# A change to a kernel

A Trainium2 kernel in raw Bass. Each change is traced through the code before it is run; then its result is given, and at the end why.

## The inputs

From the reference program:

~~~python
kernel_name = 'mk_seq_postln_d1_jaxref_r8_c8509b'
_drawn_inputs = setup_inputs
def setup_inputs(seed: int=0):
    np.random.seed(seed)
    _w = jnp.asarray
    def _L0_attn_setup():
        import jax, jax.numpy as jnp
        import numpy as np
        B, T, D, H = (2, 256, 128, 16)
        HD = D // H
        key = jax.random.key(seed)
        ks = jax.random.split(key, 9)
        w = lambda k, shp: jax.random.normal(k, shp, jnp.float32) * 0.02
        return {'x': jax.random.normal(ks[0], (B, T, D), jnp.float32), 'Wq': w(ks[1], (D, D)), 'bq': jnp.zeros((D,), jnp.float32), 'Wk': w(ks[2], (D, D)), 'bk': jnp.zeros((D,), jnp.float32), 'Wv': w(ks[3], (D, D)), 'bv': jnp.zeros((D,), jnp.float32), 'Wo': w(ks[4], (D, D)), 'bo': jnp.zeros((D,), jnp.float32), 'Wqs': w(ks[5], (3, HD)), 'bqs': jnp.zeros((3,), jnp.float32), 'Wks': w(ks[6], (3, HD)), 'bks': jnp.zeros((3,), jnp.float32), 'Wvs': w(ks[7], (3, HD)), 'bvs': jnp.zeros((3,), jnp.float32), 'temp': jnp.float32(1.0)}
    _L0_attn_in = _L0_attn_setup()
    def _L0_ffn_setup():
        import jax, jax.numpy as jnp
        import numpy as np
        HIDDEN = 128
        INTER = 512
        key = jax.random.key(seed)
        k1, k2, k3, k4, k5 = jax.random.split(key, 5)
        hidden_states = jax.random.normal(k1, (4, 256, HIDDEN), dtype=jnp.float32)
        W1 = jax.random.normal(k2, (HIDDEN, INTER), dtype=jnp.float32) * (1.0 / np.sqrt(HIDDEN))
        b1 = jax.random.normal(k3, (INTER,), dtype=jnp.float32) * 0.02
        W2 = jax.random.normal(k4, (INTER, HIDDEN), dtype=jnp.float32) * (1.0 / np.sqrt(INTER))
        b2 = jax.random.normal(k5, (HIDDEN,), dtype=jnp.float32) * 0.02
        return {'hidden_states': hidden_states, 'W1': W1, 'b1': b1, 'W2': W2, 'b2': b2}
    _L0_ffn_in = _L0_ffn_setup()
    _d = {'L0_attn_x': _L0_attn_in['x'], 'L0_attn_Wq': _L0_attn_in['Wq'], 'L0_attn_bq': _L0_attn_in['bq'], 'L0_attn_Wk': _L0_attn_in['Wk'], 'L0_attn_bk': _L0_attn_in['bk'], 'L0_attn_Wv': _L0_attn_in['Wv'], 'L0_attn_bv': _L0_attn_in['bv'], 'L0_attn_Wo': _L0_attn_in['Wo'], 'L0_attn_bo': _L0_attn_in['bo'], 'L0_attn_Wqs': _L0_attn_in['Wqs'], 'L0_attn_bqs': _L0_attn_in['bqs'], 'L0_attn_Wks': _L0_attn_in['Wks'], 'L0_attn_bks': _L0_attn_in['bks'], 'L0_attn_Wvs': _L0_attn_in['Wvs'], 'L0_attn_bvs': _L0_attn_in['bvs'], 'L0_attn_temp': _L0_attn_in['temp'], 'L0_ffn_W1': _L0_ffn_in['W1'], 'L0_ffn_b1': _L0_ffn_in['b1'], 'L0_ffn_W2': _L0_ffn_in['W2'], 'L0_ffn_b2': _L0_ffn_in['b2']}
    _x0 = _d['L0_attn_x']
    _d['L0_attn_x'] = jax.random.normal(jax.random.fold_in(jax.random.key(seed), 1), (4, 1024, 128), dtype=_x0.dtype)
    del _x0
    return _d
def setup_inputs(seed=0):
    import zlib
    import numpy as np
    out = dict(_drawn_inputs(seed))
    spreads = {'L0_attn_bq': (0.0, 0.8),
     'L0_attn_bk': (0.0, 0.8),
     'L0_attn_bv': (0.0, 0.387),
     'L0_attn_bo': (0.0, 0.1),
     'L0_attn_bqs': (0.0, 0.8),
     'L0_attn_bks': (0.0, 0.8),
     'L0_attn_bvs': (0.0, 0.8)}
    factors = {'L0_attn_Wq': 8.0,
     'L0_attn_Wk': 8.0,
     'L0_attn_Wv': 8.0,
     'L0_attn_Wqs': 8.0,
     'L0_attn_Wks': 8.0,
     'L0_attn_Wvs': 8.0,
     'L0_ffn_b1': 5.084,
     'L0_ffn_b2': 3.42}
    for name, (base, spread) in spreads.items():
        noise = np.random.default_rng([zlib.crc32(name.encode()), seed]).standard_normal(out[name].shape)
        drawn = base * np.exp(spread * noise) if base else spread * noise
        out[name] = jnp.asarray(drawn.astype(out[name].dtype))
    for name, factor in factors.items():
        out[name] = (out[name] * factor).astype(out[name].dtype)
    return out
~~~

## The kernel

This version passes the check below. Parts that the changes do not touch are left out, as marked.

~~~python
from contextlib import ExitStack
import numpy as np
import concourse.bass as bass
from concourse import mybir
F32 = mybir.dt.float32
BF16 = mybir.dt.bfloat16
ACT = mybir.ActivationFunctionType
ALU = mybir.AluOpType
AX_X = mybir.AxisListType.X
BATCH, TOK, D, H = 4, 1024, 128, 16
HD = D // H
INTER = 512
P = 128
HALF = TOK // 2
TILES = TOK // P
HT = HALF // P
GROUPS = 4
GH = H // GROUPS
UNITS = 2 * GROUPS
FC = INTER // P
KM = 6 * HD
KB = KM + 3
KS = KB + 3
WARMING = 16
C3 = 3 * H
CR = 64 + C3
VW = 32
EPS = 1e-5
ROWJ = ("max_rows", "norm", "wo", "ffn2", "v", "bd")
TWO_ONES = float(np.array([0x3F803F80], np.uint32).view(np.float32)[0])
SCORE_RING, ROW_RING = 3, 2
_W = {}
_at = 0
for _name, _width in (
    ("ident", P), ("wqT", P), ("wkT", P), ("wk", P), ("wv", P), ("selAC", CR), ("selBD", CR), ("cols", 16),
    ("wvT", P), ("wqs", P), ("bqs", H), ("bv_row", P), ("woT", P), ("bo_row", P), ("b2_row", P),
    ("w1", INTER), ("w2", INTER)):
    _W[_name] = (_at, _width)
    _at += _width
W_COLS = _at
W_FIRST = _W["wvT"][0]
COL = {"bq": 0, "bk": 1, "bv": 2, "bksAC": 3, "bvsBD": 4, "temp": 5, "sign": 6, "b1": 7}
COUNTS = {
    "weights": {"score": 1},
    "x_load": {"x": 16},
    "xT": {"score": 1},
    "ac": {"score": 1},
    "bd": {"row": 1},
    "q": {"score": 1},
    "k": {"score": 1},
    "kbias": {"score": 1},
    "v": {"row": 1},
    "split": {"split": 1, "pool_step": 3},
    "split_first": {"split": 1, "dve_step": 3},
    "store_kb": {"kb_stored": 16},
    "stage_v": {"staged": 1},
    "max_split": {"max_split": 1, "dve_step": 3},
    "max_rows": {"row": 1, "max_stored": 16},
    "resid": {"resid": 16, "resid_bo": 1},
    "norm": {"row": 1, "dve_step": 1},
    "warm": {},
    "oT": {"score": 1},
    "wo": {"row": 1},
    "stats1": {"dve_step": 1, "ln_stats": 1, "pool_step": 2, "ln1": 1, "x1_b2": 1},
    "x1T": {"score": 1},
    "ffn1": {"score": 1},
    "ffn2": {"row": 1},
    "stats2": {"dve_step": 1, "ln_stats": 1, "pool_step": 2, "out": 1, "out_stored": 16},
}
NAMES = ("score", "row", "pv", "saved", "x", "split", "stored0", "stored1", "stored2", "stored3", "kb_stored", "loaded0", "loaded1", "loaded2", "loaded3",
         "staged", "max_split", "max_stored", "shift0", "shift1", "resid", "resid_bo", "ln_stats", "ln1", "x1_b2", "out",
         "out_stored", "dve_step", "pool_step")
LOAD_DMAS, LOAD_KB_DMAS, SHIFT_DMAS, STORE_DMAS = 4, 2, 2, 6
LEAD = 12
def counts_of(job):
    kind, i = job[0], job[1]
    if kind == "store":
        return {f"stored{i}": 16 * STORE_DMAS}
    if kind == "load":
        return {f"loaded{i % GROUPS}": 16 * LOAD_DMAS}
    if kind == "load_kb":
        return {f"loaded{i % GROUPS}": 16 * LOAD_KB_DMAS}
    if kind == "max_rows":
        return COUNTS[kind] | {f"shift{i % 2}": 16 * SHIFT_DMAS}
    return COUNTS[kind]
def tail_jobs(half):
    jobs = {(0, 0): [("resid", half)], (0, 6): [("oT", half)], (0, 7): [("wo", half)], (1, 0): [("stats1", half)],
            (1, 3): [("x1T", half)], (3, 0): [("ffn2", half)], (3, 1): [("stats2", half)]}
    for t in range(HT):
        jobs[(0, t)] = jobs.get((0, t), []) + [("norm", (half, t))]
    for c, at in enumerate(((1, 4), (1, 5), (2, 4), (2, 5))):
        jobs[at] = [("ffn1", (half, c))]
    return jobs
PROJECT = {(0, 0): [("x_load", 0)], (0, 4): [("xT", 0)], (0, 5): [("xT", 1)], (1, 1): [("q", 0)], (1, 2): [("q", 1)],
           (1, 3): [("split", 0)], (1, 6): [("ac", 0)], (1, 7): [("bd", 0)], (2, 1): [("ac", 1)], (2, 2): [("bd", 1)],
           (2, 3): [("k", 0)], (2, 6): [("k", 1)], (2, 7): [("split", 1), ("kbias", 0)], (3, 4): [("kbias", 1)],
           (3, 5): [("split", 2)], (3, 6): [("v", 0)],
           (4, 6): [("store", 0), ("store_kb", 0)], (4, 7): [("store", 1)], (5, 2): [("store", 2)], (5, 3): [("store", 3)]}
PROJECT_FIRST = [("xT", 0), ("xT", 1), ("q", 0), ("q", 1), ("split_first", (0, None)), ("ac", 0), ("ac", 1), ("bd", 0),
                 ("bd", 1), ("k", 0), ("k", 1), ("kbias", 0), ("kbias", 1), ("split_first", (1, 0)),
                 ("split_first", (1, 1)), ("split_first", (2, None)), ("store", 0), ("store_kb", 0), ("load", 0),
                 ("load_kb", 0), ("store", 1), ("load", 1), ("load_kb", 1), ("store", 2), ("load", 2), ("load_kb", 2),
                 ("store", 3), ("load", 3), ("load_kb", 3), ("v", 0), ("stage_v", 0), ("stage_v", 1), ("stage_v", 2),
                 ("stage_v", 3)]
class Step:
    def __init__(self, exp=None, maxima=(), pv=None, finished=None, jobs=()):
        self.exp, self.maxima, self.pv, self.finished, self.jobs = exp, list(maxima), pv, finished, list(jobs)
def max_tiles(step):
    return [(step // TILES, n // GH, n % GH) for n in (2 * (step % TILES), 2 * (step % TILES) + 1)]
def batch_steps(project_next, tail_before):
    steps = []
    for u in range(UNITS):
        for s in range(TILES):
            jobs = []
            if s == 4 and (u + 1 < UNITS or project_next):
                jobs.append(("max_split", u + 1))
            if s == 5 and (u + 1 < UNITS or project_next):
                jobs.append(("max_rows", u + 1))
            if tail_before and (u, s) == (0, 1):
                jobs += [("load", -1), ("load_kb", -1), ("stage_v", -1)]
            if tail_before:
                jobs += tail_jobs(1).get((u, s), [])
            jobs += tail_jobs(0).get((u - GROUPS, s), [])
            if project_next:
                jobs += PROJECT.get((u, s), [])
                if u > GROUPS and s == 1:
                    jobs += [("load", u - GROUPS - 1), ("load_kb", u - GROUPS - 1), ("stage_v", u - GROUPS - 1)]
            ahead = u * TILES + s + LEAD
            maxima = max_tiles(ahead) if ahead < UNITS * TILES or project_next else []
            any_before = tail_before or (u, s) != (0, 0)
            pv = divmod(u * TILES + s - 1, TILES) if any_before else None
            steps.append(Step((u, s), maxima, pv, u - 1 if s == 0 and any_before else None, jobs))
    if not project_next:
        steps.append(Step(None, [], (UNITS - 1, TILES - 1), UNITS - 1))
    return steps
def opening_steps():
    steps = [Step(jobs=[("weights", 0), ("x_load", 0)] + PROJECT_FIRST)]
    for step in range(LEAD):
        chain = [("max_split", 0), ("max_rows", 0)] if step == TILES else []
        steps.append(Step(maxima=max_tiles(step), jobs=chain))
    steps[-1].jobs.append(("warm", 0))
    return steps
def closing_steps():
    return [Step(jobs=j) for _, j in sorted(tail_jobs(1).items())]
class Segment:
    def __init__(self, steps):
        self.steps = steps
        self.total = dict.fromkeys(NAMES, 0)
        self.number = {}
        for n, step in enumerate(steps):
            if step.exp:
                for hh in range(GH):
                    self._count("score", ("exp", step.exp, hh))
            for tile in step.maxima:
                self._count("row", ("max", tile))
            if step.pv:
                self._count("pv", step.pv)
            if step.finished is not None:
                self._count("saved", step.finished)
            for job in step.jobs:
                for name, by in counts_of(job).items():
                    self._count(name, job, by)
    def _count(self, name, key, by=1):
        self.total[name] += by
        self.number[name, key] = self.total[name]
    def after(self, name, key):
        return self.base[name] + self.number.get((name, key), 0)
def build(nc, x, w, out):
    opening = Segment(opening_steps())
    first = Segment(batch_steps(True, False))
    middle = Segment(batch_steps(True, True))
    last = Segment(batch_steps(False, True))
    closing = Segment(closing_steps())
    loops = BATCH - 2
    def start_of(segment, i=0):
        before = {opening: [], first: [opening], middle: [opening, first], last: [opening, first] + [middle] * loops,
                  closing: [opening, first] + [middle] * loops + [last]}[segment]
        base = {n: sum(s.total[n] for s in before) for n in NAMES}
        if segment is middle:
            base = {n: i * middle.total[n] + base[n] if middle.total[n] else base[n] for n in NAMES}
        segment.base = base
        segment.opening, segment.closing = segment is opening, segment is closing
        segment.batch = {opening: -1, first: 0, middle: i + 1, last: BATCH - 1, closing: BATCH}[segment]
    def program(eng, emit):
        for segment in (opening, first):
            start_of(segment)
            emit(segment)
        with eng.Fori(0, loops) as i:
            start_of(middle, i)
            emit(middle)
        for segment in (last, closing):
            start_of(segment)
            emit(segment)
    def wait(eng, sem, count):
        if not isinstance(count, int) or count > 0:
            eng.wait_ge(sem, count)
    def last_of_group(i):
        return (GROUPS + i if i >= 0 else -1, TILES - 1)
    def alone(eng):
        eng.nop(nofuse=True)
    with ExitStack() as ctx:
        def sb(name, shape, dt):
            return ctx.enter_context(nc.sbuf_tensor(name, shape, dt))
        wt = sb("wt", [P, W_COLS], F32)
# ... lines 205 to 242 left out
        row_bank = [ctx.enter_context(nc.psum_tensor(f"row_bank{i}", [P, TOK], F32)) for i in range(ROW_RING)]
        score_bank = [ctx.enter_context(nc.psum_tensor(f"score_bank{i}", [P, HALF], F32)) for i in range(SCORE_RING)]
        pv_bank = ctx.enter_context(nc.psum_tensor("pv_bank", [P, HALF], F32))
        stacked = [nc.dram_tensor(f"stacked_{n}", (P, 6, TOK), BF16, kind="Internal").ap() for n in "qk"]
        stacked_kb = nc.dram_tensor("stacked_kb", (H, 3, TOK), BF16, kind="Internal").ap()
        stacked_max = nc.dram_tensor("stacked_max", (2, GH * 3 * HT, P), BF16, kind="Internal").ap()
        S = {n: ctx.enter_context(nc.semaphore(n)) for n in
# ... lines 250 to 253 left out
              "shift1_loaded", "resid_loaded", "resid_biased", "ln_stats", "rstd_ready", "ln1_done", "x1_biased", "out_ready", "out_stored",
              "dve_step", "pool_step")}
        group_stored = [S[f"group{g}_stored"] for g in range(GROUPS)]
        group_loaded = [S[f"group{g}_loaded"] for g in range(GROUPS)]
        shift_loaded = [S["shift0_loaded"], S["shift1_loaded"]]
        def W(name, a=0, n=None, rows=slice(0, P)):
            at, width = _W[name]
            return wt[rows, at + a:at + (width if n is None else a + n)]
        def col(name, i=0, rows=slice(0, P)):
            return W("cols", COL[name] + i, 1, rows)
        def half_of(t, h):
            return t[:, h * HALF:(h + 1) * HALF]
        def by_tile(bank):
            return bank.rearrange("p (t d) -> p t d", d=D)
        def head_rows(hh):
            return 64 * (hh % 2), hh // 2
        block = ctx.enter_context(nc.Block())
        @block.tensor
        def _(pe):
            def emit(seg):
                def score_slot(key):
                    n = seg.number["score", key] - 1
                    wait(pe, S["score_read"], seg.base["score"] + max(n - SCORE_RING + 1, 0))
                    return score_bank[n % SCORE_RING]
                def row_slot(key):
                    n = seg.number["row", key] - 1
                    wait(pe, S["row_read"], seg.base["row"] + max(n - ROW_RING + 1, 0))
                    return row_bank[n % ROW_RING]
                def scores(u, c, hh):
                    r, pair = head_rows(hh)
                    qh, g = divmod(u, GROUPS)
                    bank = score_slot(("exp", (u, c), hh))
                    rows = slice(r, r + KS)
                    nc.tensor.matmul(bank[:], k_op[rows, 2 * g + pair, c * P:(c + 1) * P],
                                     q_op[rows, 2 * g + pair, qh * HALF:(qh + 1) * HALF],
                                     start=True, stop=True).then_inc(S["score_filled"], 1)
                def max_pass(tiles):
                    for tile in tiles:
                        unit, t, hh = tile
                        r, pair = head_rows(hh)
                        qh, g = divmod(unit % UNITS, GROUPS)
                        if t == 0 and hh == 0:
                            wait(pe, group_loaded[g], seg.after(f"loaded{g}", ("load_kb", g)) if unit >= UNITS
                                 or unit < 2 else seg.after(f"loaded{g}", ("load_kb", g - GROUPS)))
                        bank = row_slot(("max", tile))
                        q0 = qh * HALF + t * P
                        for kh in range(2):
                            mm = nc.tensor.matmul(half_of(bank, kh), q_op[r:r + KB, 2 * g + pair, q0:q0 + P],
                                                  half_of(k_op[r:r + KB, 2 * g + pair], kh), start=True, stop=True)
                            if kh:
                                mm.then_inc(S["row_filled"], 1)
                            yield
                def values(u, c):
                    g = u % GROUPS
                    wait(pe, S["score_read"], seg.after("score", ("exp", (u, c), GH - 1)))
                    if c == 0:
                        wait(pe, S["attn_saved"], seg.after("saved", u - 1))
                        if u < GROUPS:
                            wait(pe, S["values_staged"], seg.after("staged", ("stage_v", u - GROUPS)))
                    for hh in range(GH):
                        mm = nc.tensor.matmul(pv_bank[VW * hh:VW * (hh + 1), :], v_cur[:, c, GH * g + hh, :],
                                              probs[:, c % 2, hh, :], start=(c == 0), stop=(c == TILES - 1))
                    mm.then_inc(S["pv_done"], 1)
                def job(kind, i):
                    if kind == "weights":
                        pe.wait_ge(S["w_first"], 16)
                        bank = score_slot((kind, i))
                        for n, (a, s, b) in enumerate((("wk", "selAC", "bk"), ("wv", "selBD", "bv"))):
                            nc.tensor.matmul(bank[:, n * CR:(n + 1) * CR], W(a), W(s), start=True, stop=True)
                            mm = nc.tensor.matmul(bank[0:CR, 2 * CR + n:2 * CR + n + 1], W(s), col(b),
                                                  start=True, stop=True)
                        mm.then_inc(S["score_filled"], 1)
                    elif kind == "xT":
                        wait(pe, S["x_loaded"], seg.after("x", ("x_load", 0)))
                        bank = score_slot((kind, i))
                        for t in range(HT):
                            mm = nc.tensor.transpose(bank[:, t * P:(t + 1) * P], x_in[:, HT * i + t, :], W("ident"))
                        mm.then_inc(S["score_filled"], 1)
                    elif kind in ("q", "ac"):
                        wait(pe, S["score_read"], seg.after("score", ("xT", i)))
                        if kind == "ac" and seg.opening:
                            pe.wait_ge(S["score_read"], seg.after("score", ("weights", 0)))
                        bank = score_slot((kind, i))
                        lhs, rows = (W("wqT"), P) if kind == "q" else (w_ac[:, 0:CR], CR)
                        nc.tensor.matmul(bank[0:rows, :], lhs, half_of(xT, i), start=True,
                                         stop=True).then_inc(S["score_filled"], 1)
                    elif kind == "bd":
                        bank = row_slot((kind, i))
                        nc.tensor.matmul(bank[0:CR, 0:HALF], w_ac[:, CR:2 * CR], half_of(xT, i), start=True,
                                         stop=True).then_inc(S["row_filled"], 1)
                    elif kind == "k":
                        wait(pe, S["row_read"], seg.after("row", ("bd", i)))
                        if seg.opening and i == 0:
                            pe.wait_ge(S["prepared"], 5)
                        bank = score_slot((kind, i))
                        nc.tensor.matmul(bank[:], W("wkT"), half_of(xT, i), start=True, stop=False)
                        nc.tensor.matmul(bank[:], wqs_s[0:CR, :], half_of(cross[0:CR], i), start=False,
                                         stop=True).then_inc(S["score_filled"], 1)
                    elif kind == "kbias":
                        bank = score_slot((kind, i))
                        nc.tensor.matmul(bank[0:H, :], bqs_s[0:CR, :], half_of(cross[0:CR], i), start=True,
                                         stop=True).then_inc(S["score_filled"], 1)
                    elif kind == "v":
                        if seg.opening:
                            pe.wait_ge(S["w_rest"], 16)
                        bank = by_tile(row_slot((kind, i))[:])
                        for t in range(TILES):
                            mm = nc.tensor.matmul(bank[:, t, :], xT[:, t * P:(t + 1) * P], W("wvT"),
                                                  start=True, stop=True)
                        mm.then_inc(S["row_filled"], 1)
                    elif kind == "max_rows":
                        wait(pe, S["max_split"], seg.after("max_split", ("max_split", i)))
                        bank = row_slot((kind, i))[:].bitcast(BF16)
                        alone(pe)
                        nc.tensor.transpose(bank[0:GH * 3 * HT, 0:P], max_parts[:].rearrange("p h r t -> p (h r t)"),
                                            ident_b[:]).then_inc(S["row_filled"], 1)
                    elif kind == "norm":
                        half, t = i
                        wait(pe, S["attn_saved"], seg.after("saved", GROUPS - 1 if half == 0 else -1))
                        bank = by_tile(row_slot((kind, i))[:])
                        for g in range(GROUPS):
                            mm = nc.tensor.transpose(bank[:, g, :], attn[:, half, g, t * P:(t + 1) * P], W("ident"))
                        mm.then_inc(S["row_filled"], 1)
                    elif kind == "warm":
                        for _ in range(WARMING):
                            nc.tensor.matmul(pv_bank[:], ident_b[:], half_of(parts[0][:, 0, :], 0),
                                             start=True, stop=True)
                    elif kind == "oT":
                        wait(pe, S["row_read"], seg.after("row", ("norm", (i, HT - 1))))
                        bank = score_slot((kind, i))
                        for t in range(HT):
                            mm = nc.tensor.transpose(bank[:, t * P:(t + 1) * P], o_tok[:, t, :], W("ident"))
                        mm.then_inc(S["score_filled"], 1)
                    elif kind == "wo":
                        wait(pe, S["score_read"], seg.after("score", ("oT", i)))
                        bank = by_tile(row_slot((kind, i))[:])
                        for t in range(HT):
                            mm = nc.tensor.matmul(bank[:, t, :], oT[:, t * P:(t + 1) * P], W("woT"),
                                                  start=True, stop=True)
                        mm.then_inc(S["row_filled"], 1)
                    elif kind == "x1T":
                        wait(pe, S["ln1_done"], seg.after("ln1", ("stats1", i)))
                        bank = score_slot((kind, i))
                        for t in range(HT):
                            mm = nc.tensor.transpose(bank[:, t * P:(t + 1) * P], x1[:, t, :], W("ident"))
                        mm.then_inc(S["score_filled"], 1)
                    elif kind == "ffn1":
                        half, c = i
                        wait(pe, S["score_read"], seg.after("score", ("x1T", half)))
                        bank = score_slot((kind, i))
                        nc.tensor.matmul(bank[:], W("w1", c * P, P), x1T[:], start=True,
                                         stop=True).then_inc(S["score_filled"], 1)
                    elif kind == "ffn2":
                        wait(pe, S["score_read"], seg.after("score", ("ffn1", (i, FC - 1))))
                        bank = by_tile(row_slot((kind, i))[:])
                        for t in range(HT):
                            for c in range(FC):
                                mm = nc.tensor.matmul(bank[:, t, :], hid[:, c, t * P:(t + 1) * P], W("w2", c * P, P),
                                                      start=(c == 0), stop=(c == FC - 1))
                        mm.then_inc(S["row_filled"], 1)
                for step in seg.steps:
                    rows = max_pass(step.maxima)
                    if step.exp:
                        u, c = step.exp
                        if c == 0:
                            key = ("max_rows", u)
                            wait(pe, shift_loaded[u % 2], seg.after(f"shift{u % 2}", key))
                        for hh in range(GH):
                            if hh == GH - 1 and not step.maxima and step.pv:
                                values(*step.pv)
                            scores(u, c, hh)
                            next(rows, None)
                    for _ in rows:
                        pass
                    for kind, i in step.jobs:
                        if kind == "max_rows":
                            job(kind, i)
                    if step.pv and (step.maxima or not step.exp):
                        values(*step.pv)
                    for kind, i in step.jobs:
                        if not (kind == "max_rows"):
                            job(kind, i)
            program(pe, emit)
        @block.scalar
        def _(act):
            def emit(seg):
                def filled(key):
                    n = seg.number["score", key] - 1
                    wait(act, S["score_filled"], seg.base["score"] + n + 1)
                    return score_bank[n % SCORE_RING]
                def job(kind, i):
                    if kind == "weights":
                        bank = filled((kind, i))
                        nc.scalar.activation(w_ac[:], bank[:, 0:2 * CR], ACT.Identity)
                        nc.scalar.activation(b_ac[0:CR, 0:1], bank[0:CR, 2 * CR:2 * CR + 1], ACT.Identity,
                                             bias=col("bksAC", rows=slice(0, CR)))
                        nc.scalar.activation(b_ac[0:CR, 1:2], bank[0:CR, 2 * CR + 1:2 * CR + 2], ACT.Identity,
                                             bias=col("bvsBD", rows=slice(0, CR))).then_inc(S["score_read"], 1)
                    elif kind == "xT":
                        bank = filled((kind, i))
                        nc.scalar.activation(half_of(xT, i), bank[:], ACT.Identity).then_inc(S["score_read"], 1)
                    elif kind == "ac":
                        bank = filled((kind, i))
                        if seg.opening and i == 0:
                            act.wait_ge(S["score_read"], seg.after("score", ("weights", 0)))
                        nc.scalar.activation(half_of(k3v[0:CR], i), bank[0:CR, :], ACT.Identity,
                                             bias=b_ac[0:CR, 0:1]).then_inc(S["score_read"], 1)
                    elif kind in ("q", "k", "kbias"):
                        bank = filled((kind, i))
                        which = ("q", "k", "kbias").index(kind)
                        if i == 0:
                            wait(act, S["parts_split"], seg.base["split"])
                        if kind == "q":
                            if seg.opening and i == 0:
                                act.wait_ge(S["prepared"], 1)
                            nc.scalar.activation(half_of(val[0], i), bank[:], ACT.Identity, scale=col("temp"),
                                                 bias=bq_t[:]).then_inc(S["score_read"], 1)
                        elif kind == "k":
                            nc.scalar.activation(half_of(val[1], i), bank[:], ACT.Identity,
                                                 bias=col("bk")).then_inc(S["score_read"], 1)
                        else:
                            nc.scalar.activation(half_of(val[2][0:H], i), bank[0:H, :],
                                                 ACT.Identity).then_inc(S["score_read"], 1)
                    elif kind == "oT":
                        bank = filled((kind, i))
                        nc.scalar.activation(oT[:], bank[:], ACT.Identity).then_inc(S["score_read"], 1)
                    elif kind == "x1T":
                        bank = filled((kind, i))
                        nc.scalar.activation(x1T[:], bank[:], ACT.Identity).then_inc(S["score_read"], 1)
                    elif kind == "ffn1":
                        bank = filled((kind, i))
                        nc.scalar.activation(hid[:, i[1], :], bank[:], ACT.Relu,
                                             bias=col("b1", i[1])).then_inc(S["score_read"], 1)
                for step in seg.steps:
                    if step.exp:
                        u, c = step.exp
                        wait(act, S["pv_done"], seg.after("pv", divmod(TILES * u + c - 2, TILES)))
                        for hh in range(GH):
                            bank = filled(("exp", (u, c), hh))
                            nc.scalar.activation(probs[:, c % 2, hh, :], bank[:], ACT.Exp).then_inc(S["score_read"], 1)
                    if step.finished is not None:
                        wait(act, S["pv_done"], seg.after("pv", step.pv))
                        qh, g = divmod(step.finished % UNITS, GROUPS)
                        nc.scalar.activation(attn[:, qh, g, :], pv_bank[:], ACT.Identity).then_inc(S["attn_saved"], 1)
                    for kind, i in step.jobs:
                        job(kind, i)
            act.wait_ge(S["w_first"], 16)
            program(act, emit)
        @block.vector
        def _(dve):
            done = [0]
            def emit(seg):
                done[0] = 0
                def then(ins):
                    done[0] += 1
                    ins.then_inc(S["dve_step"], 1)
                    dve.wait_ge(S["dve_step"], seg.base["dve_step"] + done[0])
                def filled(key):
                    n = seg.number["row", key] - 1
                    wait(dve, S["row_filled"], seg.base["row"] + n + 1)
                    return row_bank[n % ROW_RING]
                def statistics(tiles):
                    for t in tiles:
                        last = nc.vector.bn_stats(stats[:, t, :], pre_ln[:, t, :])
                    return last
                def mean_and_variance(to, done_sem):
                    then(statistics(range(HT // 2, HT)))
                    alone(dve)
                    for t in range(HT):
                        last = nc.vector.bn_aggr(mean_var[:, t, :], stats[:, t, :])
                    last.then_inc(S["ln_stats"], 1)
                    if seg.closing:
                        dve.wait_ge(S["rstd_ready"], 1 if to is x1 else 2)
                        if to is y:
                            dve.wait_ge(S["out_stored"], seg.base["out_stored"])
                        for t in range(HT):
                            last = nc.vector.tensor_scalar(to[:, t, :], pre_ln[:, t, :], mean_var[:, t, 0:1],
                                                           rstd[:, t:t + 1], ALU.subtract, ALU.mult)
                        last.then_inc(done_sem, 1)
                def job(kind, i):
                    if kind == "bd":
                        bank = filled((kind, i))
                        dve.wait_ge(S["score_read"], seg.after("score", ("ac", i)))
                        nc.vector.scalar_tensor_tensor(out=half_of(cross[0:CR], i), in0=bank[0:CR, 0:HALF],
                                                       scalar=b_ac[0:CR, 1:2], in1=half_of(k3v[0:CR], i),
                                                       op0=ALU.add, op1=ALU.mult).then_inc(S["row_read"], 1)
                    elif kind == "split_first":
                        which, half = i
                        rows, name = ((P, "q"), (P, "k"), (H, "kbias"))[which]
                        cols = slice(0, TOK) if half is None else slice(HALF * half, HALF * (half + 1))
                        v, part, r = val[which][0:rows, cols], parts[which][0:rows, :, cols], rest[0:rows, cols]
                        dve.wait_ge(S["score_read"], seg.after("score", (name, 1 if half is None else half)))
                        wait(dve, S["parts_split"], seg.after("split", (kind, i)) - 1)
                        then(nc.vector.tensor_copy(part[:, 0, :], v))
                        then(nc.vector.tensor_tensor(r, v, part[:, 0, :], ALU.subtract))
                        then(nc.vector.tensor_copy(part[:, 1, :], r))
                        nc.vector.tensor_tensor(part[:, 2, :], r, part[:, 1, :],
                                                ALU.subtract).then_inc(S["parts_split"], 1)
                    elif kind == "v":
                        bank = filled((kind, i))
                        wait(dve, S["values_staged"], seg.after("staged", ("stage_v", -1)))
                        bv = W("bv_row").unsqueeze(1).broadcast_to([P, TILES, D])
                        nc.vector.tensor_tensor(v_next[:], by_tile(bank[:]), bv, ALU.add).then_inc(S["row_read"], 1)
                    elif kind == "max_split":
                        buf = i % 2
                        tile = ("max", (i, HT - 1, GH - 1))
                        dve.wait_ge(S["row_read"], seg.after("row", tile))
                        nm, r = neg_max[:, buf], max_rest
                        then(nc.vector.tensor_copy(max_parts[:, :, 0, :], nm))
                        then(nc.vector.tensor_tensor(r[:, 0], nm, max_parts[:, :, 0, :], ALU.subtract))
                        then(nc.vector.tensor_copy(max_parts[:, :, 1, :], r[:, 0]))
                        nc.vector.tensor_tensor(max_parts[:, :, 2, :], r[:, 0], max_parts[:, :, 1, :],
                                                ALU.subtract).then_inc(S["max_split"], 1)
                    elif kind == "max_rows":
                        bank = filled((kind, i))
                        wait(dve, S["max_stored"], seg.after("max_stored", (kind, i)) - 16)
                        nc.vector.tensor_copy(max_row[:], bank[:].bitcast(BF16)[0:GH * 3 * HT, 0:P])\
                            .then_inc(S["row_read"], 1)
                    elif kind == "norm":
                        bank = filled((kind, i))
                        heads = bank[:, 0:GROUPS * P].rearrange("p (h r) -> p h r", r=VW)
                        then(nc.vector.reciprocal(recip[:, i[1], :], heads[:, :, HD]))
                        nc.vector.tensor_tensor(o_tok[:, i[1], :].rearrange("p (h d) -> p h d", d=HD),
                                                heads[:, :, 0:HD], recip[:, i[1], :].unsqueeze(2).broadcast_to([P, H, HD]),
                                                ALU.mult).then_inc(S["row_read"], 1)
                    elif kind == "wo":
                        bank = filled((kind, i))
                        wait(dve, S["resid_biased"], seg.after("resid_bo", ("resid", i)))
                        wait(dve, S["out_ready"], seg.after("out", ("stats2", i)) - 1)
                        b = by_tile(bank[:, 0:HALF])
                        nc.vector.tensor_tensor(pre_ln[:], b, resid_bo[:], ALU.add).then_inc(S["row_read"], 1)
                        dve.wait_ge(S["row_read"], seg.after("row", (kind, i)))
                        statistics(range(HT // 2))
                    elif kind == "ffn2":
                        bank = filled((kind, i))
                        wait(dve, S["x1_biased"], seg.after("x1_b2", ("stats1", i)))
                        b = by_tile(bank[:, 0:HALF])
                        nc.vector.tensor_tensor(pre_ln[:], b, x1_b2[:], ALU.add).then_inc(S["row_read"], 1)
                        dve.wait_ge(S["row_read"], seg.after("row", (kind, i)))
                        statistics(range(HT // 2))
                    elif kind == "stats1":
                        mean_and_variance(x1, S["ln1_done"])
                    elif kind == "stats2":
                        mean_and_variance(y, S["out_ready"])
                for step in seg.steps:
                    for tile in step.maxima:
                        unit, t, hh = tile
                        bank = filled(("max", tile))
                        nc.vector.tensor_reduce(neg_max[:, unit % 2, hh, t:t + 1], bank[:], AX_X, ALU.max,
                                                negate=True).then_inc(S["row_read"], 1)
                    for kind, i in step.jobs:
                        job(kind, i)
            nc.vector.memset(k_op[:].rearrange("p a t -> p (a t)").bitcast(F32), TWO_ONES).then_inc(S["cleared"], 1)
            dve.wait_ge(S["w_first"], 16)
            nc.vector.tensor_scalar(bq_t[:], col("bq"), col("temp"), None, ALU.mult).then_inc(S["prepared"], 1)
            nc.vector.tensor_copy(ident_b[:], W("ident")).then_inc(S["prepared"], 1)
# ... lines 610 to 617 left out
        def _(pool):
            def emit(seg):
                done = [0]
                def then(ins):
                    done[0] += 1
                    ins.then_inc(S["pool_step"], 1)
                    pool.wait_ge(S["pool_step"], seg.base["pool_step"] + done[0])
                    alone(pool)
# ... lines 626 to 638 left out
                def job(kind, i):
                    if kind == "split":
                        rows = H if i == 2 else P
                        v, part, r = val[i][0:rows, :], parts[i], rest[0:rows, :]
                        pool.wait_ge(S["score_read"], seg.after("score", (("q", "k", "kbias")[i], 1)))
                        alone(pool)
                        for g in range(GROUPS):
                            wait(pool, group_stored[g], seg.base[f"stored{g}"])
                            alone(pool)
                        wait(pool, S["kb_stored"], seg.base["kb_stored"])
                        alone(pool)
                        then(nc.gpsimd.tensor_copy(part[0:rows, 0, :], v))
                        then(nc.gpsimd.tensor_tensor(r, v, part[0:rows, 0, :], ALU.subtract))
                        then(nc.gpsimd.tensor_copy(part[0:rows, 1, :], r))
                        nc.gpsimd.tensor_tensor(part[0:rows, 2, :], r, part[0:rows, 1, :],
                                                ALU.subtract).then_inc(S["parts_split"], 1)
                    elif kind == "stage_v":
                        pool.wait_ge(S["row_read"], seg.after("row", ("v", min(i, 0))))
                        if not seg.opening:
                            pool.wait_ge(S["pv_done"], seg.after("pv", last_of_group(i)))
                        alone(pool)
                        g = i % GROUPS
                        heads = slice(GH * g, GH * (g + 1))
                        nc.gpsimd.tensor_copy(v_cur[:, :, heads, 0:HD],
                                              v_next[:].rearrange("p t (h d) -> p t h d", d=HD)[:, :, heads, :])\
                            .then_inc(S["values_staged"], 1)
                    elif kind == "resid":
                        wait(pool, S["resid_loaded"], seg.after("resid", (kind, i)))
                        wait(pool, S["ln1_done"], seg.after("ln1", ("stats1", i)) - 1)
                        nc.gpsimd.tensor_tensor(resid_bo[:], resid_in[:],
                                                W("bo_row").unsqueeze(1).broadcast_to([P, HT, D]),
                                                ALU.add).then_inc(S["resid_biased"], 1)
                    elif kind == "stats1":
                        last = normalise(x1, (kind, i))
                        if last:
                            last.then_inc(S["ln1_done"], 1)
                        pool.wait_ge(S["ln1_done"], seg.after("ln1", (kind, i)))
                        nc.gpsimd.tensor_tensor(x1_b2[:], x1[:], W("b2_row").unsqueeze(1).broadcast_to([P, HT, D]),
                                                ALU.add).then_inc(S["x1_biased"], 1)
                    elif kind == "stats2":
                        wait(pool, S["out_stored"], seg.after("out_stored", (kind, i)) - 16)
                        last = normalise(y, (kind, i))
                        if last:
                            last.then_inc(S["out_ready"], 1)
# ... lines 683 to 694 left out
        def _(sp):
            def batch_rows(t, b, half=None):
                rows = t[bass.ds(b, 1)].rearrange("b (t p) d -> p (b t) d", p=P)
                return rows if half is None else rows[:, half * HT:(half + 1) * HT, :]
            def emit(seg):
                def job(kind, i):
# ... lines 701 to 729 left out
                    elif kind == "load":
                        g = i % GROUPS
                        sp.wait_ge(group_stored[g], seg.after(f"stored{g}", ("store", i)))
                        alone(sp)
                        if not seg.opening:
                            sp.wait_ge(S["pv_done"], seg.after("pv", last_of_group(i)))
                        for j in range(2):
# ... lines 737 to 743 left out
                    elif kind == "load_kb":
# ... lines 745 to 747 left out
                        for j in range(2):
                            heads = slice(GH * g + j, GH * (g + 1), 2)
                            sp.dma_start(k_op[64 * j + KM:64 * j + KB, 2 * g:2 * g + 2, :],
                                         stacked_kb[heads].rearrange("h r t -> r h t")).then_inc(group_loaded[g], 16)
                    elif kind == "max_rows":
                        sp.wait_ge(S["row_read"], seg.after("row", (kind, i)))
                        sp.dma_start(stacked_max[i % 2], max_row[:]).then_inc(S["max_stored"], 16)
# ... lines 755 to 785 left out
    def put(name, a, at=0):
        a = np.atleast_2d(a)
        w[0:a.shape[0], _W[name][0] + at:_W[name][0] + at + a.shape[1]] = a
# ... lines 789 to 811 left out
def kernel(**inputs):
    import concourse.bacc as bacc
    from concourse.bass_utils import run_bass_kernel_spmd
    nc = bacc.Bacc("TRN2", target_bir_lowering=False, num_devices=1)
    arrays = {"x": np.ascontiguousarray(inputs["L0_attn_x"]), "weights": pack(inputs)}
    x, w = (nc.dram_tensor(n, a.shape, F32, kind="ExternalInput").ap() for n, a in arrays.items())
    out = nc.dram_tensor("out", (BATCH, TOK, D), F32, kind="ExternalOutput").ap()
    build(nc, x, w, out)
    return run_bass_kernel_spmd(nc, [arrays], core_ids=[0]).results[0]["out"]
~~~

## The check

Each version is built for the chip and then run in the instruction-level simulator with its race detector on. The run must end, and the outputs must be finite and agree with the reference within bounds. A version can fail by a data race, a semaphore race, a deadlock, NaN or inf, wrong values, a read of memory that it has not written, or a refusal by the build. The simulator fills memory that was never written with NaN and refuses most reads of bytes that still belong to an earlier tile.

## Change 1, to the kernel above

~~~diff
--- before.py
+++ after.py
@@ -426,12 +426,12 @@
                     for _ in rows:
                         pass
                     for kind, i in step.jobs:
-                        if kind == "max_rows":
+                        if True:
                             job(kind, i)
                     if step.pv and (step.maxima or not step.exp):
                         values(*step.pv)
                     for kind, i in step.jobs:
-                        if not (kind == "max_rows"):
+                        if not (True):
                             job(kind, i)
             program(pe, emit)
         @block.scalar
~~~

### Trace

1. Inventory. Hunk 1, first line: the PE filter `if kind == "max_rows":` becomes `if True:`, so every job of a step is emitted ahead of `values(*step.pv)`. Hunk 1, second line: `if not (True):` empties the later job loop. Touched: the PE queue order of jobs against the `pv_bank` matmuls, in steps where `step.pv and (step.maxima or not step.exp)`. Among the semaphores involved are `pv_done`, `attn_saved`, `score_read` and `row_read`. No buffer, shape, slot number or count changes, because `Segment` still counts by class, not by PE order.

2. Opening segment. No opening step has `exp` or `pv`, so `values` is never called there. The jobs come after the maxima as before: weights, xT, q and the rest in the first step, warm in the last. Order is unchanged, and this part closes.

3. First segment, early steps. Step (0,0) has `any_before` False, so `pv` is None. Step (0,4) has pv (0,3), `ahead` 16, and job xT; xT now precedes values(0,3). Can xT block on that values call? xT needs `x_loaded` and a score slot, hence `score_read` of the step's exps. ACT at (0,4) waits `pv_done` for divmod(2, 8) = (0,2), which PE issued in step (0,3). That closes: xT does not need values(0,3).

4. Middle trips. At (1,1), q waits `score_read` of xT (0). At (2,3), k waits `row_read` of bd, which DVE supplies after `score_read` of ac. ACT's exps in each step need only pv two tiles back, already issued one step earlier. max_rows at s == 5 was already ahead of values. The SP side of x_load is in omitted lines, and nothing is guessed about it. None of these printed waits names the current step's pv.

5. Are the operands of the delayed values call still protected? `probs[:, c % 2]` is rewritten by ACT only after `wait(act, S["pv_done"], ...)`. The values call keeps its own `score_read`, `attn_saved` and `values_staged` waits. A later emission on PE leaves these guards in place, so no new race is shown here.

6. Step (4,0) of the first segment. `ahead` = 32 + 0 + 12 = 44, below 64, so maxima exist and values is placed after the jobs. `pv` = divmod(31, 8) = (3,7); `finished` = 3. `tail_jobs(0).get((0, 0))` gives [("resid", 0), ("norm", (0, 0))]. PE ignores resid and emits norm.

7. What does norm wait on? `wait(pe, S["attn_saved"], seg.after("saved", GROUPS - 1 if half == 0 else -1))`, with half 0, is key 3. Saved counts in this segment: finished 0 at (1,0) is 1, finished 1 is 2, finished 2 is 3, finished 3 at (4,0) is 4. The opening total is 0, so PE waits for `attn_saved` >= 4.

8. Who supplies the fourth increment? Only ACT, in `nc.scalar.activation(attn[:, qh, g, :], pv_bank[:], ...).then_inc(S["attn_saved"], 1)`, after `wait(act, S["pv_done"], seg.after("pv", step.pv))`. The key is (3,7). The pv count starts at 1 for (0,0) in step (0,1), so (3,7) is 32.

9. Who raises `pv_done` to 32? `mm.then_inc(S["pv_done"], 1)` at the end of values(3,7). On PE this is now emitted after norm (0,0). Before norm only values(0,0) to values(3,6) have been issued, 31 increments. Matmuls run in program order on PE, and a wait in its stream holds back what follows. PE holds at `attn_saved` >= 4 and ACT at `pv_done` >= 32. Could another instruction break the ring? No printed line elsewhere increments either semaphore. The ring stays closed on every schedule. Before the change, values(3,7) preceded norm in this step.

10. Can the exps of (4,0) hide it? ACT runs them first, needing pv (3,6) = 31, which is met, and then stops at 32. DVE stops at norm's `row_filled`; other queues drain and stop.

11. Remaining places. The middle and last segments have the same shape at (0,0): norm (1,0) waits for saved key -1, whose source is values(-1,7) behind it; in the middle segment maxima exist. These are never reached. The last segment's final step, without exp, has no jobs.

12. Weighing. Steps before (4,0) show no fault in the printed lines. The cycle norm(0,0), attn save, values(3,7), norm(0,0) is certain and comes first. The forecast is that the kernel will stop with PE and ACT waiting on each other.

Verdict before the run: it deadlocks (chance of passing: 2 in 100).

### Result

The version deadlocked.

~~~text
DeadlockException: Deadlock detected!
simulate(): machine quiescent with 18 timeline(s) still parked — deadlock:
  core 0 I-10400: parked on SemWait { wait: SyncWait { sync_type: semaphore, id: 108, ant_name: Some("row_read"), wait_mode: sem_ge_imm, wait_value: Some(116), wait_reg: None }, receive_overhead_ns: 0 }
  core 0 I-5750: parked on SemWait { wait: SyncWait { sync_type: semaphore, id: 109, ant_name: Some("pv_done"), wait_mode: sem_ge_imm, wait_value: Some(32), wait_reg: None }, receive_overhead_ns: 8 }
  core 0 I-8313: parked on SemWait { wait: SyncWait { sync_type: semaphore, id: 107, ant_name: Some("row_filled"), wait_mode: sem_ge_imm, wait_value: Some(102), wait_reg: None }, receive_overhead_ns: 7 }
[cut]
~~~

## Trying a fix

Steps 7 to 9 found it: ACT is parked at pv_done 32, the count of values(3,7). DVE's row_filled 102 is norm (0,0): opening 28, then 66 maxima and 8 jobs. Row_read 116 is the later max_rows (4,5), likely SP's wait. The rest is cut.

~~~diff
--- before.py
+++ after.py
@@ -427,10 +427,10 @@
                         pass
                     for kind, i in step.jobs:
-                        if True:
+                        if kind != "norm" or step.finished is None:
                             job(kind, i)
                     if step.pv and (step.maxima or not step.exp):
                         values(*step.pv)
                     for kind, i in step.jobs:
-                        if not (True):
+                        if kind == "norm" and step.finished is not None:
                             job(kind, i)
             program(pe, emit)
~~~

Norm goes behind values only where the step finishes a unit, so values(3,7) can release the save; (0,0) of the middle and last segments gets the same cure. Those steps have no other job on PE but ffn2, at (3,0) and (7,0), whose inputs are older. Every other job keeps its early place, and no count or row order changes. The left-out SP and Pool lines are the remaining risk, and a small one. Chance of passing: 93 in 100.

The patched version passed the check.

The run confirms that both segments with a norm at (0,0), and (4,0), now end with right values; the patched version was not run on a chip. The patch cures the fault. It gives up only the early place of `norm` with t = 0, which needs the save that `values` feeds; the norms of t = 1 to 3 stay early. No printed line shows another place to mend. The two edited filters were tested only together.

## Why change 1 failed

A producer may not stand behind a wait that depends on it in one engine's stream. The rule comes from the code: PE emits both in one queue and matmuls complete in program order. Before the change, only `max_rows` moved ahead of `values`, and it does not wait on `attn_saved`. A chip would hang too: the Trainium skill's overview gives each engine its own instruction stream, synchronised only through semaphores, and this ring needs no particular timing.

The trace in hindsight. Steps 7 to 9 decided it, and they hold when recounted. Step 10's claim that DVE stops at norm is borne out by the message. The failing run got past the early jobs of step 3 of the trace, and those of step 4 as they stand in the first segment, to (4,0), as forecast. It never reached the later segments of step 11; the patched version did, with norm behind `values` at their (0,0) and the other jobs early. Step 4 left the SP side of x_load open because its lines are left out; the verdict did not rest on it.

To carry over. When jobs are moved ahead of a producer in one engine's stream, follow each moved job's wait through the other engines and check whether it leads back to that producer, including at the unit boundaries where a finished result is saved.
